# A change to a kernel

A Trainium2 kernel in Tile. Each change is traced through the code before it is run; then its result is given, and at the end why.

## The inputs

From the reference program:

~~~python
kernel_name = 'mk_xattn_ffn_d2_seqx_r4_1d689b'
~~~

The reference program's inputs, by name, type and shape:

~~~text
x: float32 [4, 1024, 256]
ctx_1024: float32 [4, 77, 256]
mask_BxSxS2_ff0: float32 [4, 1024, 77]
L0_xattn_Wq: float32 [256, 256]
L0_xattn_bq: float32 [256]
L0_xattn_Wk: float32 [256, 256]
L0_xattn_bk: float32 [256]
L0_xattn_Wv: float32 [256, 256]
L0_xattn_bv: float32 [256]
L0_xattn_Wo: float32 [256, 256]
L0_xattn_bo: float32 [256]
L0_ffn_proj_w: float32 [6, 256]
L0_ffn_anchors: float32 [6, 6]
L0_ffn_routing_temp: float32 []
L0_ffn_w1: float32 [6, 256, 128]
L0_ffn_w2: float32 [6, 128, 256]
L1_xattn_w_q: float32 [256, 256]
L1_xattn_w_kv: float32 [256, 32]
L1_xattn_w_concat: float32 [256, 256]
L1_ffn_w1: float32 [256, 1024]
L1_ffn_b1: float32 [1024]
L1_ffn_w2: float32 [1024, 256]
L1_ffn_b2: float32 [256]
~~~

## The kernel

This version passes the check below. Parts that the changes do not touch are left out, as marked.

~~~python
from contextlib import ExitStack
import concourse.bass as bass
import concourse.tile as tile
from concourse import mybir
from concourse.masks import make_identity
from concourse._compat import with_exitstack
F32 = mybir.dt.float32
F32R = mybir.dt.float32r
F16 = mybir.dt.float16
I32 = mybir.dt.int32
I16 = mybir.dt.int16
AF = mybir.ActivationFunctionType
ALU = mybir.AluOpType
AX = mybir.AxisListType
PSUM = bass.MemoryType.PSUM
DRAM = bass.MemoryType.DRAM
NB = 8
TB = 512
T = 77
MAGIC = 1.5 * 2.0 ** 15
PSB, EB, STB, QB, NUM, HL, XN = 3, 4, 4, 1, 2, 3, 1
KK, GB, HB, HLB, WB, LAG = 3, 3, 4, 4, 2, 2
def general(tc, x, ctxt, mask, Wq, bq, Wk, bk, Wv, bv, Wo, bo,
            proj_w, anchors, temp, f0w1, f0w2, w_q, w_kv, w_cat, f1w1, f1b1, f1w2, f1b2, out):
    nc = tc.nc
    V, S, G, PE, SP = nc.vector, nc.scalar, nc.gpsimd, nc.tensor, nc.sync
    es = ExitStack()
    wp = es.enter_context(tc.tile_pool(name="gen_w", bufs=1))
    p = es.enter_context(tc.tile_pool(name="gen", bufs=1))
    ps = es.enter_context(tc.tile_pool(name="gen_ps", bufs=1, space=PSUM))
# ... lines 31 to 33 left out
    id_ = wp.tile([128, 128], F32, name="g_id")
    make_identity(nc, id_)
    def bank(name, bufs=2):
        return ps.tile([128, 512], F32, name=name, tag="b", bufs=4)
    def rows(src, n, name):
        t = wp.tile([128, n], F32, name=name)
        SP.dma_start(out=t, in_=bass.AP(src.tensor, src.offset, [[0, 128], [1, n]]))
        return t
    def chunks(W, cols, name):
        t = wp.tile([128, W.shape[0] // 128, cols], F32, name=name)
        SP.dma_start(out=t, in_=W.rearrange("(c p) f -> p c f", p=128))
        return t
    def transposed(W, name):
        raw = p.tile([128, 2, 256], F32, name=name + "_r", tag="raw")
        SP.dma_start(out=raw, in_=W.rearrange("(c p) i -> p c i", p=128))
        t = wp.tile([128, 2, 256], F32, name=name)
        for i in range(2):
            pt = bank("g_wT")
            for o in range(2):
                PE.transpose(pt[:, o * 128:o * 128 + 128], raw[:, o, i * 128:i * 128 + 128], id_)
            V.tensor_copy(t[:, i, :], pt[:, 0:256])
        return t
# ... lines 56 to 59 left out
    for i in range(2):
        t = wp.tile([128, 2, 256], F32, name=f"g_kv{i}")
        for c in range(2):
            V.tensor_copy(t[:, c, :].rearrange("p (h d) -> p h d", d=16),
                          kvr[:, c, 16 * i:16 * i + 16][:, None, :].to_broadcast([128, 16, 16]))
        kv1.append(t)
    e1 = wp.tile([128, 2, 6, 128], F32, name="g_e1")
    for e in range(6):
# ... lines 68 to 72 left out
    an, tp = rows(anchors.rearrange("e d -> (e d)"), 36, "g_an"), rows(temp, 1, "g_tp")
    V.tensor_scalar(tp, tp, 0.1, None, ALU.max)
    V.reciprocal(tp, tp)
    V.tensor_scalar(tp, tp, 0.5, None, ALU.mult)
    pw = wp.tile([6, 256], F32, name="g_pw")
    SP.dma_start(out=pw, in_=proj_w)
    pj = wp.tile([128, 2, 6], F32, name="g_pj")
# ... lines 80 to 83 left out
    mlt = wp.tile([128, 6, 6], F32, name="g_mlt")
    G.memset(mlt, 1.0)
    G.affine_select(out=mlt, in_=mlt, compare_op=ALU.is_gt, fill=0.0, base=0, pattern=[[1, 6], [-1, 6]], channel_multiplier=0)
    thr = wp.tile([128, 6], F32, name="g_thr")
    for e in range(6):
        G.memset(thr[:, e:e + 1], float(e - 3))
    hm8 = wp.tile([128, 8], F32, name="g_hm8")
# ... lines 91 to 93 left out
    qtr = wp.tile([128, 1], F32, name="g_qtr")
    V.memset(qtr, 0.25)
    def norm(src):
        st = p.tile([128, 6], F32, name="g_st", tag="st")
        mv = p.tile([128, 2], F32, name="g_mv", tag="mv")
        V.bn_stats(st, src)
        V.bn_aggr(mv, st)
        v = p.tile([128, 1], F32, name="g_v", tag="v")
        y = p.tile([128, 1], F32, name="g_y", tag="y")
        t = p.tile([128, 1], F32, name="g_t", tag="t")
# ... lines 104 to 110 left out
        xn = p.tile([128, 256], F32, name="g_xn", tag="xn")
        V.tensor_scalar(xn, src, mv[:, 0:1], y[:, 0:1], ALU.subtract, ALU.mult)
        return turn(xn, 2)
    def turn(src, n, rows_=128):
        t = p.tile([128, n, 128], F32, name="g_T", tag=f"T{n}", bufs=2)
        for lo in range(0, n, 4):
            m = min(4, n - lo)
            pt = bank("g_Tp")
            for c in range(m):
                PE.transpose(pt[:, c * 128:c * 128 + rows_], src[:, (lo + c) * 128:(lo + c) * 128 + 128], id_[:rows_, :rows_])
            V.tensor_copy(t[:, lo:lo + m, 0:rows_], pt.rearrange("p (c r) -> p c r", r=128)[:, 0:m, 0:rows_])
        return t
    def product(o, xT, n, W):
        for c in range(n):
            PE.matmul(o, xT(c), W(c), start=(c == 0), stop=(c == n - 1))
    def attention(X, cT, it, wq, wk_, wv_, wo, bias, masked):
        xT = norm(X)
        q = p.tile([128, 256], F32, name="g_q", tag="q")
        pq = bank("g_pq")
        product(pq[:, 0:256], lambda c: xT[:, c, :], 2, lambda c: wq[:, c, :])
        k = p.tile([T, 256], F32, name="g_k", tag="k")
        pk = bank("g_pk")
        product(pk[0:T, 0:256], lambda c: cT[:, c, 0:T], 2, lambda c: wk_[:, c, :])
        v = p.tile([T, 256], F32, name="g_v2", tag="v2")
        pv = bank("g_pv")
        product(pv[0:T, 0:256], lambda c: cT[:, c, 0:T], 2, lambda c: wv_[:, c, :])
        if bias:
            V.tensor_tensor(q, pq[:, 0:256], bq_b, ALU.add)
            V.tensor_tensor(k, pk[0:T, 0:256], bk_b[0:T], ALU.add)
            V.tensor_tensor(v, pv[0:T, 0:256], bv_b[0:T], ALU.add)
        else:
            V.tensor_copy(q, pq[:, 0:256])
            V.tensor_copy(k, pk[0:T, 0:256])
# ... lines 144 to 146 left out
        s = p.tile([128, 16, T], F32, name="g_s", tag="s")
        if masked:
            mk = p.tile([128, T], F32, name="g_mk", tag="mk")
            SP.dma_start(out=mk, in_=mt[bass.ds(it, 1)].rearrange("o p k -> (o p) k"))
        for c in range(2):
            km = p.tile([128, 8, T], F32, name="g_km", tag="km")
            V.tensor_tensor(km, kT[:, c, 0:T][:, None, :].to_broadcast([128, 8, T]),
                            hm8[:, :, None].to_broadcast([128, 8, T]), ALU.mult)
            for j in range(2):
# ... lines 156 to 159 left out
                if masked:
                    V.scalar_tensor_tensor(o, pr, 0.25, mk[:, None, :].to_broadcast([128, 4, T]), ALU.mult, ALU.add)
                else:
                    V.tensor_scalar(o, pr, 0.25, None, ALU.mult)
        m = p.tile([128, 16], F32, name="g_m", tag="m")
        V.tensor_reduce(m, s, AX.X, ALU.max)
        V.tensor_tensor(s, s, m[:, :, None].to_broadcast([128, 16, T]), ALU.subtract)
        S.activation(s, s, AF.Exp)
        V.tensor_reduce(m, s, AX.X, ALU.add)
        V.reciprocal(m, m)
        V.tensor_tensor(s, s, m[:, :, None].to_broadcast([128, 16, T]), ALU.mult)
        po = bank("g_po")
        for h0 in range(0, 16, 4):
# ... lines 173 to 175 left out
            sT = p.tile([T, 512], F32, name="g_sT", tag="sT")
# ... lines 177 to 180 left out
        a = p.tile([128, 256], F32, name="g_a", tag="xn")
# ... lines 182 to 185 left out
        if bias:
            t = p.tile([128, 256], F32, name="g_ob", tag="q")
            V.tensor_tensor(t, pr[:, 0:256], bo_b, ALU.add)
            V.tensor_tensor(X, X, t, ALU.add)
        else:
            V.tensor_tensor(X, X, pr[:, 0:256], ALU.add)
    def experts(X):
# ... lines 193 to 195 left out
        q = p.tile([128, 6], F32, name="g_rq", tag="rq")
        S.activation(q, pz[:, 0:6], AF.Tanh, scale=1.0 / 0.3)
        A = p.tile([128, 6, 6], F32, name="g_rA", tag="rA")
        l, r1, r2, sel = (p.tile([128, 6], F32, name="g_r" + n, tag="r" + n) for n in ("l", "1", "2", "s"))
# ... lines 200 to 210 left out
        s = p.tile([128, 1], F32, name="g_rsum", tag="rsum")
# ... lines 212 to 216 left out
        for e in range(6):
            ph = bank("g_ph")
            product(ph[:, 0:128], lambda c: e1[:, c, e, :], 2, lambda c: xT[:, c, :])
            g = p.tile([128, 128], F32, name="g_g", tag="g")
            S.activation(g, ph[:, 0:128], AF.Gelu_apprx_tanh)
            po = bank("g_pe")
            PE.matmul(po[:, 0:256], g, e2[:, e, :], start=True, stop=True)
            V.scalar_tensor_tensor(X, po[:, 0:256], l[:, e:e + 1], X, ALU.mult, ALU.add)
    def fix(z, n):
        s = p.tile([128, n], F32, name="g_f1", tag="f1")
        r = p.tile([128, n], F32, name="g_f2", tag="f2")
        V.tensor_scalar(s, z, 0.0, None, ALU.is_ge)
        V.tensor_scalar(s, s, 65536.0, 32768.0, ALU.mult, ALU.subtract)
        V.tensor_tensor(r, z, s, ALU.add)
        V.tensor_tensor(r, r, s, ALU.subtract)
        V.tensor_tensor(r, r, z, ALU.subtract)
        V.tensor_tensor(s, z, z, ALU.mult)
        V.tensor_scalar(s, s, 2.0 ** 30, None, ALU.is_lt)
        V.tensor_tensor(r, r, s, ALU.mult)
        V.tensor_tensor(z, z, r, ALU.add)
    def piecewise(z, n):
        c = p.tile([128, n], F32, name="g_c", tag="c")
        V.tensor_scalar(c, z, 4.0, -4.0, ALU.min, ALU.max)
        k = p.tile([128, n], I16, name="g_ki", tag="ki")
        kl = p.tile([128, n], I16, name="g_kl", tag="kl")
        V.tensor_scalar(k, c, 256.0, None, ALU.mult)
        V.tensor_scalar(kl, k, -64, None, ALU.bitwise_and)
        V.tensor_scalar(k, k, 63, None, ALU.bitwise_and)
        g0 = p.tile([128, n], F32, name="g_g0", tag="f1")
        g1 = p.tile([128, n], F32, name="g_g1", tag="f2")
        S.activation(g0, kl, AF.Gelu, scale=1.0 / 256)
        S.activation(g1, kl, AF.Gelu, bias=qtr[:, 0:1], scale=1.0 / 256)
        V.tensor_tensor(g1, g1, g0, ALU.subtract)
        V.scalar_tensor_tensor(g1, k, 1.0 / 64, g1, ALU.mult, ALU.mult)
        V.tensor_tensor(g0, g0, g1, ALU.add)
        V.tensor_tensor(c, z, c, ALU.is_equal)
        V.tensor_tensor(g0, g0, c, ALU.mult)
        V.scalar_tensor_tensor(z, z, 4.0, z, ALU.is_gt, ALU.mult)
        V.tensor_tensor(z, z, g0, ALU.add)
    def dense(X):
        xT = norm(X)
        h = p.tile([128, 1024], F32, name="g_h", tag="h")
        for j in range(2):
            ph = bank("g_ph1")
            product(ph, lambda c: xT[:, c, :], 2, lambda c: u1[:, c, 512 * j:512 * j + 512])
            V.tensor_tensor(h[:, 512 * j:512 * j + 512], ph, b1[:, 512 * j:512 * j + 512], ALU.add)
        for j in range(2):
            z = h[:, 512 * j:512 * j + 512]
# ... lines 265 to 270 left out
        y = p.tile([128, 256], F32, name="g_yo", tag="xn")
# ... lines 272 to 274 left out
    with tc.For_i(0, 32, 1) as it:
        X = p.tile([128, 256], F32, name="g_X", tag="X")
        SP.dma_start(out=X, in_=xt[bass.ds(it, 1)].rearrange("o p d -> (o p) d"))
        cx = p.tile([T, 256], F32, name="g_cx", tag="cx")
        SP.dma_start(out=cx, in_=ctxt[bass.ds(it // 8, 1)].rearrange("o p d -> (o p) d"))
        cT = p.tile([128, 2, 128], F32, name="g_cT", tag="cT")
# ... lines 281 to 292 left out
):
    nc = tc.nc
    V, S, G, PE, SP = nc.vector, nc.scalar, nc.gpsimd, nc.tensor, nc.sync
    const = ctx.enter_context(tc.tile_pool(name="const", bufs=1))
    dr = ctx.enter_context(tc.tile_pool(name="dr", bufs=2, space=DRAM))
    work = ExitStack()
    ps = work.enter_context(tc.tile_pool(name="ps", bufs=1, space=PSUM))
    setup = ExitStack()
    su = setup.enter_context(tc.tile_pool(name="su", bufs=1))
    xf = x.rearrange("b n d -> (b n) d").rearrange("(t p) d -> p t d", p=128)
    of = out.rearrange("b n d -> (b n) d").rearrange("(t p) d -> p t d", p=128)
    def bank(name):
        return ps.tile([128, 512], F32, name=name, tag="b", bufs=PSB)
    ident = const.tile([128, 128], F32, name="ident")
    make_identity(nc, ident)
    xs = const.tile([128, 32, 256], F32, name="xs")
    bad = const.tile([128, 24], F32, name="bad")
    V.memset(bad, 0.0)
    def load_x(b):
        SP.dma_start(out=xs[:, 4 * b:4 * b + 4, :], in_=xf[:, 4 * b:4 * b + 4, :])
    def col_vec(src, n, name):
        t = const.tile([128, n], F32, name=name)
        SP.dma_start(out=t, in_=src.rearrange("(c p) -> p c", p=128))
        return t
    def row_bcast(src, parts, n, name, pool):
        t = pool.tile([parts, n], F32, name=name)
        SP.dma_start(out=t, in_=src[None, :].to_broadcast([parts, n]))
        return t
    PERM = [(0, 0, 0, 48), (0, 48, 192, 16), (0, 64, 48, 48), (0, 112, 208, 16),
            (1, 0, 96, 48), (1, 48, 224, 16), (1, 64, 144, 48), (1, 112, 240, 16)]
    def raw_of(W, name):
        raw = su.tile([128, 2, 256], F32, name=name + "_raw")
        SP.dma_start(out=raw, in_=W.rearrange("(c p) i -> p c i", p=128))
        return raw
    def turned(raw, name):
        for ic in range(2):
            pt = bank(name + "_pt")
            for oc in range(2):
                PE.transpose(pt[:, oc * 128:oc * 128 + 128], raw[:, oc, ic * 128:ic * 128 + 128], ident)
            yield ic, pt[:, 0:256]
    cx = su.tile([77, 4, 256], F32, name="cx")
    SP.dma_start(out=cx, in_=ctxt.rearrange("b t d -> t b d"))
    load_x(0)
    rawk, rawq, rawv = raw_of(Wk, "Wk"), raw_of(Wq, "Wq"), raw_of(Wv, "Wv")
    bkc = col_vec(bk, 2, "bkc")
    bqc = col_vec(bq, 2, "bqc")
    bv_b = row_bcast(bv, 77, 256, "bv_b", su)
    load_x(1)
    rawo = raw_of(Wo, "Wo")
    bo_b = row_bcast(bo, 128, 256, "bo_b", const)
    ctxT = const.tile([128, 2, 308], F32, name="ctxT")
# ... lines 344 to 348 left out
    WkT = su.tile([128, 2, 256], F32, name="WkT")
    for ic, pt in turned(rawk, "Wk"):
        S.copy(WkT[:, ic, :], pt)
    selneg = su.tile([16, 11, 128], F32, name="selneg")
# ... lines 353 to 360 left out
    Kst = [const.tile([112, 11, 128], F16, name=f"Kst{i}") for i in range(2)]
    Vst = [const.tile([128, 11, 64], F32, name=f"Vst{i}") for i in range(2)]
    Kmx = [const.tile([128, 2, 308], F16, name=f"Kmx{i}") for i in range(2)]
    ones = const.tile([128, 2], F32, name="ones")
    G.memset(ones, 1.0)
    dens = su.tile([128, 4], F32, name="dens")
    def rows_one(dst, lo, hi):
        G.tensor_copy(dst, ones[:, 0:1])
        G.affine_select(out=dst, in_=dst, compare_op=ALU.is_ge, fill=0.0, base=-lo,
                        pattern=[[0, 1]], channel_multiplier=1)
        G.affine_select(out=dst, in_=dst, compare_op=ALU.is_ge, fill=0.0, base=hi,
                        pattern=[[0, 1]], channel_multiplier=-1)
# ... lines 373 to 376 left out
    hm = const.tile([128, 4], F32, name="hm")
    hm2 = su.tile([128, 4], F32, name="hm2")
# ... lines 379 to 390 left out
    KV = {}
    def kv_k(L, pool, tag, WkT, bkc):
        KD = dr.tile([256, 3, 308], F16, name=f"KD{L}", tag="KD", bufs=2)
        KH = pool.tile([128, 2, 308], F16, name=f"KH{L}", **tag)
        KL = pool.tile([128, 2, 308], F16, name=f"KL{L}", **tag)
        for m in range(2):
# ... lines 397 to 399 left out
            kf = pool.tile([128, 308], F32, name="kf", **tag)
            if bkc is not None:
                V.tensor_scalar(kf, pk[:, 0:308], bkc[:, m:m + 1], 16.0, ALU.add, ALU.mult)
            else:
                V.tensor_scalar(kf, pk[:, 0:308], 16.0, None, ALU.mult)
            V.tensor_copy(KH[:, m, :], kf)
            V.tensor_tensor(KL[:, m, :], kf, KH[:, m, :], ALU.subtract)
            V.tensor_reduce(bad[:, 4 * L + m:4 * L + m + 1], kf, AX.X, ALU.max, apply_absolute_value=True)
        V.tensor_scalar(bad[:, 4 * L:4 * L + 2], bad[:, 4 * L:4 * L + 2], 16.0 * 24.0, None, ALU.is_ge)
        kv = KD.rearrange("(c p) s n -> p c s n", p=128)
# ... lines 410 to 413 left out
    def kv_v(L, pool, tag, WvT, bv_b):
        VD = dr.tile([4, 77, 256], F32, name=f"VD{L}", tag="VD", bufs=2)
        for b in range(4):
# ... lines 417 to 419 left out
            vs = pool.tile([77, 256], F32, name="vs", **tag)
            if bv_b is not None:
                V.tensor_tensor(vs, pv[0:77, 0:256], bv_b, ALU.add)
            else:
                V.tensor_copy(vs, pv[0:77, 0:256])
            SP.dma_start(out=VD[b], in_=vs)
        KV["V", L] = VD
    kv_k(0, su, {}, WkT, bkc)
    def split_T(raw, name, tag, scale):
        h = const.tile([128, 2, 256], F32R, name=name + "_h", tag=tag + "_h")
        l = const.tile([128, 2, 256], F32R, name=name + "_l", tag=tag + "_l")
        for ic, pt in turned(raw, name):
            S.activation(h[:, ic, :], pt, AF.Copy, scale=scale)
            V.scalar_tensor_tensor(l[:, ic, :], pt, scale, h[:, ic, :], ALU.mult, ALU.subtract)
        return h, l
    WA = {}
    V.tensor_scalar(bqc, bqc, 4.0, None, ALU.mult)
    WA["q", 0] = split_T(rawq, "Wq", "wq", 4.0)
    WvT = su.tile([128, 2, 256], F32, name="WvT")
# ... lines 439 to 441 left out
    rp = su.tile([128, 2, 256], F32, name="Wo_rp")
# ... lines 443 to 445 left out
    for c in range(2):
        sq = su.tile([128, 256], F32, name=f"sqq{c}")
        S.activation(sq, rawq[:, c, :], AF.Square)
        V.tensor_reduce(bad[:, 2 + c:3 + c], sq, AX.X, ALU.add)
    def norm_bad(dst, b, limit, scale, n):
        t = const.tile([128, n], F32, name="nbt", tag=f"nbt{n}")
        if b is None:
            V.tensor_scalar(dst, dst, (limit / 16.2 * scale) ** 2, None, ALU.is_ge)
            return
        u = const.tile([128, n], F32, name="nbu", tag=f"nbu{n}")
        V.tensor_scalar(t, b, -1.0, limit, ALU.mult, ALU.add)
        V.tensor_scalar(u, b, limit, None, ALU.add)
        V.tensor_tensor(t, t, u, ALU.min)
        V.tensor_scalar(t, t, 0.0, 1.0 / 16.2 * scale, ALU.max, ALU.mult)
        V.tensor_tensor(t, t, t, ALU.mult)
        V.tensor_tensor(dst, dst, t, ALU.is_ge)
    bqr = const.tile([128, 2], F32, name="bqr")
# ... lines 463 to 465 left out
    mp = work.enter_context(tc.tile_pool(name="mp", bufs=1))
    def mt(shape, dt, name, tag, bufs):
        return mp.tile(shape, dt, name=name, tag=tag, bufs=bufs)
    def parts(raws, h, l, scale=None):
        for load, reg in raws:
            sh = list(reg(h).shape)
            raw = mt(sh, F32, "raw", "kk", KK)
            load(raw)
            if scale:
                G.tensor_scalar(raw, raw, scale, None, ALU.mult)
            G.tensor_copy(reg(h), raw)
            G.tensor_tensor(reg(l), raw, reg(h), ALU.subtract)
            yield raw
    def pair(shape, name, tag):
        return tuple(const.tile(shape, F32R, name=f"{name}_{k}", tag=f"{tag}_{k}") for k in "hl")
    def run_all(g):
        for _ in g:
            pass
    def load_rows(W, rows, cols, name, tag):
        C = rows // 128
        h, l = pair([128, C, cols], name, tag)
        Wr = W.rearrange("(c p) f -> p c f", p=128)
        step, w = max(1, 512 // cols), min(512, cols)
        run_all(parts([(lambda raw, c=c, o=o: SP.dma_start(out=raw, in_=Wr[:, c:c + step, o:o + w]),
                        lambda t, c=c, o=o: t[:, c:c + step, o:o + w])
                       for o in range(0, cols, w) for c in range(0, C, step)], h, l))
        return h, l
    def one_row():
        one2 = const.tile([128, 2], F32R, name="one2")
        V.tensor_copy(one2, ones)
        return one2
    def square_sum(raws, widths):
# ... lines 498 to 505 left out
        for m in range(n // 128):
            for i, q in enumerate(sqs):
                PE.matmul(pn[:, 2 * m:2 * m + 2], q[:, m * 128:m * 128 + 128], WA["one2"], start=(i == 0), stop=(i == len(sqs) - 1))
        return pn[:, 0:2 * (n // 128)].rearrange("p (m k) -> p m k", k=2)[:, :, 0]
    def ln_xn(b, norm):
# ... lines 511 to 525 left out
        xn = mt([128, 4, 256], F32, "xn", "xn", XN)
        nm = mt([128, 4], F32, "nm", "nm", 3)
        if norm == "act":
            V.scalar_tensor_tensor(nm, mv[:, :, 0], -1.0, y, ALU.mult, ALU.mult)
        elif norm == "pool":
            V.tensor_scalar(nm, mv[:, :, 0], -1.0, None, ALU.mult)
        for t in range(4):
            src = xs[:, 4 * b + t, :]
            if norm == "act":
                S.activation(xn[:, t, :], src, AF.Identity, bias=nm[:, t:t + 1], scale=y[:, t:t + 1])
            elif norm == "pool":
                G.tensor_scalar(xn[:, t, :], src, nm[:, t:t + 1], y[:, t:t + 1], ALU.add, ALU.mult)
            else:
                V.tensor_scalar(xn[:, t, :], src, mv[:, t, 0:1], y[:, t:t + 1], ALU.subtract, ALU.mult)
        return xn
    def xT_of(xn):
        xh = mt([128, 2, 512], F32R, "xh", "hl_h", HL)
        xl = mt([128, 2, 512], F32R, "xl", "hl_l", HL)
        for c in range(2):
            pt = bank("xT_pt")
            for t in range(4):
                PE.transpose(pt[:, t * 128:t * 128 + 128], xn[:, t, c * 128:c * 128 + 128], ident)
            S.copy(xh[:, c, :], pt)
            V.tensor_tensor(xl[:, c, :], pt, xh[:, c, :], ALU.subtract)
        return xh, xl
    def mm3(o, Wh, Wl, xh, xl, n):
        k = 0
        for c in range(n):
            for a, b in ((Wh, xh), (Wl, xh), (Wh, xl)):
                PE.matmul(o, a(c), b(c), start=(k == 0), stop=(k == 3 * n - 1))
                k += 1
    R = {}
    def prep_batch(n):
        L, b = divmod(n, 4)
        K, Vt, M = Kst[n % 2], Vst[n % 2], Kmx[n % 2]
        KD, VD = KV["K", L], KV["V", L]
        KDf = KD.rearrange("r s n -> (r s) n")
        def src(row, n, c0, w):
            return bass.AP(KDf.tensor, KDf.offset + row * 308 + b * 77 + c0, [[308, 48], [144 * 308, n], [1, w]])
        KHb = mt([128, 2, 77], F16, "KHb", "KHb", 1)
        SP.dma_start(out=KHb, in_=KD.rearrange("(c p) s n -> p c s n", p=128)[:, :, 0, b * 77:b * 77 + 77])
        SP.dma_start(out=K[0:48, 0:5, 0:77], in_=src(0, 5, 0, 77))
        SP.dma_start(out=K[48:96, 0:5, 77:128], in_=src(48, 5, 0, 51))
        SP.dma_start(out=K[0:48, 6:11, 0:26], in_=src(48, 5, 51, 26))
        SP.dma_start(out=K[48:96, 6:11, 26:103], in_=src(96, 5, 0, 77))
        SP.dma_start(out=K[48:96, 5, 0:77], in_=KDf[720:768, b * 77:b * 77 + 77])
        Vv = VD[b]
        Vg = Vv[:, 0:240].rearrange("t (g r) -> t g r", r=48)
        SP.dma_start(out=Vt[0:77, 0:5, 0:16], in_=Vg[:, :, 0:16])
        SP.dma_start(out=Vt[77:128, 0:5, 16:32], in_=Vg[0:51, :, 16:32])
        SP.dma_start(out=Vt[0:26, 6:11, 16:32], in_=Vg[51:77, :, 16:32])
        SP.dma_start(out=Vt[26:103, 6:11, 32:48], in_=Vg[:, :, 32:48])
        SP.dma_start(out=Vt[0:77, 5, 16:32], in_=Vv[:, 240:256])
        for c in range(2):
            G.tensor_tensor(
                M[:, c, :].rearrange("p (j t) -> p j t", t=77),
                KHb[:, c, :][:, None, :].to_broadcast([128, 4, 77]),
                hm[:, :, None].to_broadcast([128, 4, 77]), ALU.mult)
    def s0(i):
        b = i % 8
        R["xn", i] = ln_xn(b, "pool")
        if i < 8:
            for t in range(4):
                G.tensor_tensor(xs[:, 4 * b + t, :], xs[:, 4 * b + t, :], bo_b, ALU.add)
    def s1a(i):
        R["xT", i] = xT_of(R.pop(("xn", i)))
    def s1b(i, m):
        WqH, WqL = WA["q", i // 8]
        xh, xl = R["xT", i]
        if m == 0:
            R["q", i] = mt([128, 2, 2, 512], F16, "q", "q", QB)
        q = R["q", i]
        pq = bank("pq")
        mm3(pq, lambda c: WqH[:, c, m * 128:m * 128 + 128], lambda c: WqL[:, c, m * 128:m * 128 + 128],
            lambda c: xh[:, c, :], lambda c: xl[:, c, :], 2)
        if i < 8:
            S.activation(q[:, m, 0, :], pq, AF.Identity, bias=bqc[:, m:m + 1])
            V.scalar_tensor_tensor(q[:, m, 1, :], pq, bqc[:, m:m + 1], q[:, m, 0, :], ALU.add, ALU.subtract)
        else:
            S.copy(q[:, m, 0, :], pq)
            V.tensor_tensor(q[:, m, 1, :], pq, q[:, m, 0, :], ALU.subtract)
        if m == 1:
            R.pop(("xT", i))
            qd = dr.tile([256, 3, 512], F16, name="qd", tag="qd", bufs=2)
            qv = qd.rearrange("(c p) s n -> p c s n", p=128)
            SP.dma_start(out=qv[:, :, 0:2, :], in_=q)
            SP.dma_start(out=qv[:, :, 2, :], in_=q[:, :, 0, :])
            st2, stA, stB = (mt([112, 4, 512], F16, n, "st", STB) for n in ("st2", "stA", "stB"))
            def rd(dst, row, step, n):
                SP.dma_start(out=dst, in_=bass.AP(qd.tensor, qd.offset + row * 512, [[512, 96], [step * 512, n], [1, 512]]))
            rd(st2[0:96, 0:2, :], 12 * 48, 96, 2)
            rd(st2[0:96, 2, :], 13 * 48, 0, 1)
            rd(stA[0:96], 0, 144, 4)
            rd(stB[0:96], 48, 144, 4)
            R["st", i] = st2, stA, stB
            R["mx", i] = mt([128, 4, 16], F32, "mx", "mx", 2)
    def s2(i, t):
        M = Kmx[(i // 2) % 2]
        mx = R["mx", i]
        for c in range(2):
            for j in range(2):
                pm = bank("pm")
                PE.matmul(pm[:, 0:308], R["q", i][64 * j:64 * j + 64, c, 0, t * 128:t * 128 + 128], M[64 * j:64 * j + 64, c, :], start=True, stop=True)
                V.tensor_reduce(mx[:, t, c * 8 + j * 4:c * 8 + j * 4 + 4], pm[:, 0:308].rearrange("p (h t) -> p h t", t=77), AX.X, ALU.max)
        if t == 3:
            pmT = bank("pmT")
            for k in range(4):
                PE.transpose(pmT[0:16, k * 128:k * 128 + 128], mx[:, k, :], ident)
            mT = mt([16, 512], F16, "mT", "mT", 1)
            S.activation(mT, pmT[0:16, :], AF.Copy, scale=1.0 / 16)
            for t_, n in zip(R["st", i], (3, 4, 4)):
                SP.dma_start(out=t_[96:112, 0:n], in_=mT[:, None, :].to_broadcast([16, n, 512]))
            R.pop(("q", i))
            R.pop(("mx", i))
    def s3_slots(i):
        K, Vt = Kst[(i // 2) % 2], Vst[(i // 2) % 2]
        order = [(g, k) for g in (2, 0, 1) for k in range(2)]
        E = {}
        def scores(g, k):
            st2, stA, stB = R["st", i]
            idx = (2 * g, 2 * g + 1) if k == 0 else ((6 + 2 * g, 7 + 2 * g) if g < 2 else (10,))
            es = []
            for j, n in enumerate(idx):
                sc = ps.tile([128, 512], F32, name="sc", tag="sc", bufs=2)
                e = mt([128, 512], F32, "e", "e", EB)
                PE.matmul(sc, K[:, n, :], (st2[:, (n - 4) % 4, :] if g == 2 else stA[:, n, :] if k == 0 else stB[:, n - 6, :]), start=True, stop=True)
                S.activation(e, sc, AF.Exp, scale=1.0 / 256)
                es.append(e)
            E[g, k] = es, idx
        def av(g, k):
            es, idx = E.pop((g, k))
            if k == 0:
                R["av", i] = ps.tile([128, 512], F32, name="av", tag="av", bufs=1)
            o = R["av", i]
            for j, n in enumerate(idx):
                PE.matmul(o[64 * j:64 * j + 64, :], Vt[:, n, :], es[j],
                          start=(k == 0), stop=(k == 1 or (g == 2 and j == 1)), skip_group_check=True)
            if k == 1:
                o = R.pop(("av", i))
                if g == 2:
                    R["dd", i] = dr.tile([8, 2, 512], F32, name="dd", tag="dd", bufs=2)
                    R["a2", i] = mt([128, 512], F32, "a2", "a2", 1)
                    S.copy(R["a2", i], o)
                    R["num", i] = mt([128, 2, 512], F32, "num", "num", NUM)
                    dd = R["dd", i]
                    SP.dma_start(out=dd[3], in_=R["a2", i][48:50])
                    SP.dma_start(out=dd[7], in_=R["a2", i][63:65])
                else:
                    num = R["num", i]
                    S.copy(num[:, g, :], o)
                if g == 1:
                    R.pop(("st", i))
                    tail(i)
        def unit(k):
            def f():
                if k < 6:
                    scores(*order[k])
                if k > 0:
                    av(*order[k - 1])
            return f
        return [unit(k) for k in range(7)]
    def tail(i):
        num, a2, dd = R["num", i], R.pop(("a2", i)), R.pop(("dd", i))
        SP.dma_start(out=dd[0:3], in_=num[48:51])
        SP.dma_start(out=dd[4:7], in_=num[112:115])
        rc = mt([128, 64], F32, "rc", "rc", 2)
        SP.dma_start(out=rc, in_=dd.rearrange("h c (j n) -> (h c j) n", n=64))
        R["rc", i] = rc
        for c, r, f in ((0, 48, 0), (0, 112, 16), (1, 48, 32), (1, 112, 80)):
            SP.dma_start(out=num[r:r + 16, c, :], in_=a2[f:f + 16, :])
    def tail2(i):
        rc = R.pop(("rc", i))
        V.reciprocal(rc, rc)
        rd = dr.tile([8, 2, 512], F32, name="rd", tag="rd", bufs=2)
        SP.dma_start(out=rd.rearrange("h c (j n) -> (h c j) n", n=64), in_=rc)
        rb = mt([128, 2, 512], F32, "rb", "rb", 1)
        SP.dma_start(out=rb, in_=bass.AP(rd.tensor, rd.offset, [[1024, 8], [0, 16], [1, 1024]]))
        R["rb", i] = rb
    def s4a(i):
        num, rb = R.pop(("num", i)), R.pop(("rb", i))
        ah = mt([128, 2, 512], F32R, "ah", "hl_h", HL)
        al = mt([128, 2, 512], F32R, "al", "hl_l", HL)
        for c in range(2):
            G.tensor_tensor(num[:, c, :], num[:, c, :], rb[:, c, :], ALU.mult)
            S.copy(ah[:, c, :], num[:, c, :])
            G.tensor_tensor(al[:, c, :], num[:, c, :], ah[:, c, :], ALU.subtract)
        R["a", i] = ah, al
    def s4b(i, tp):
        WoH, WoL = WA["o", i // 8]
        ah, al = R["a", i]
        b = i % 8
        po = bank("po")
        for k in range(2):
            t = 2 * tp + k
            mm3(po[:, k * 256:k * 256 + 256],
                lambda c: ah[:, c, t * 128:t * 128 + 128], lambda c: al[:, c, t * 128:t * 128 + 128],
                lambda c: WoH[:, c, :], lambda c: WoL[:, c, :], 2)
        xr = xs[:, 4 * b + 2 * tp:4 * b + 2 * tp + 2, :]
        V.tensor_tensor(xr, xr, po.rearrange("p (k d) -> p k d", k=2), ALU.add)
        if tp == 1:
            R.pop(("a", i))
    F = {}
    def router_a(j):
        xh, xl = F["xT", j]
        pz = bank("pz")
        mm3(pz, lambda c: F["ph"][:, c, :], lambda c: F["pl"][:, c, :], lambda c: xh[:, c, :], lambda c: xl[:, c, :], 2)
        zt = mt([6, 512], F32, "zt", "g", GB)
        S.activation(zt, pz[0:6, :], AF.Tanh, scale=1.0 / 0.3)
        pq = bank("pzT")
        for t in range(4):
            PE.transpose(pq[:, 6 * t:6 * t + 6], zt[:, t * 128:t * 128 + 128], ident[:6, :6])
        qs = mt([128, 4, 6], F32, "qs", "qs", 2)
        V.tensor_copy(qs, pq[:, 0:24].rearrange("p (t d) -> p t d", d=6))
        F["qs", j] = qs
    def router_b(j):
        qs = F.pop(("qs", j))
        A = mt([128, 4, 6, 6], F32, "rA", "rA", 1)
# ... lines 743 to 754 left out
        V.tensor_tensor(r1, r1, r2, ALU.subtract)
        sel = mt([128, 4, 6], F32, "rsel", "rsel", 2)
        V.tensor_tensor(sel, r1, F["thr"][:, None, :].to_broadcast([128, 4, 6]), ALU.is_lt)
        V.tensor_tensor(r2, sel, l, ALU.mult)
        s = mt([128, 4], F32, "rs", "rs", 2)
        V.tensor_reduce(s, r2, AX.X, ALU.add)
        V.scalar_tensor_tensor(l, s[:, :, None].to_broadcast([128, 4, 6]), -0.5, l, ALU.mult, ALU.add)
        th = mt([128, 4, 6], F32, "rth", "rth", 2)
        S.activation(th, l, AF.Tanh)
        V.tensor_scalar(th, th, 0.5, 0.5, ALU.mult, ALU.add)
        w = mt([128, 6, 4], F32, "rw", "rw", 2)
        V.tensor_tensor(w.rearrange("p e t -> p t e"), th, sel, ALU.mult)
        pw = bank("pwT")
        PE.transpose(pw[0:24, 0:128], w.rearrange("p e t -> p (e t)"), ident)
        wT = mt([24, 128], F32, "wT", "wT", 2)
        V.tensor_copy(wT, pw[0:24, 0:128])
        wd = dr.tile([24, 128], F32, name="wd", tag="wd", bufs=3)
        SP.dma_start(out=wd, in_=wT)
        F["wd", j] = wd
    def gates(j, ep):
        t = mt([128, 2, 512], F32, "wb", "wb", WB)
        wd = F["wd", j]
        SP.dma_start(out=t, in_=bass.AP(wd.tensor, wd.offset + 1024 * ep, [[0, 128], [1, 1024]]))
        F["wb", j, ep] = t
    def h0(j, e):
        w1h, w1l = F["w1", 0]
        xh, xl = F["xT", j]
        ph = bank("ph")
        mm3(ph, lambda c: w1h[:, c, e, :], lambda c: w1l[:, c, e, :], lambda c: xh[:, c, :], lambda c: xl[:, c, :], 2)
        g = mt([128, 512], F32, "g", "g", GB)
        S.activation(g, ph, AF.Gelu_apprx_tanh)
        (G if e % 3 == 2 else V).tensor_tensor(g, g, F["wb", j, e // 2][:, e % 2, :], ALU.mult)
        a = mt([128, 512], F32R, "h_h", "h", HB)
        l = mt([128, 512], F32R, "h_l", "hl", HLB)
        S.copy(a, g)
        (G if e % 3 == 1 else V).tensor_tensor(l, g, a, ALU.subtract)
        F["h", j, e] = a, l
    def acc_of(j):
        return [ps.tile([128, 512], F32, name="acc", tag="acc", bufs=2) for _ in range(2)]
    def o0(j, e):
        w2h, w2l = F["w2", 0]
        a, l = F.pop(("h", j, e))
        if e == 0:
            F["acc", j] = acc_of(j)
        for tp in range(2):
            for k in range(2):
                t = 2 * tp + k
                o = F["acc", j][tp][:, k * 256:k * 256 + 256]
                for n, (p, w) in enumerate(((a, w2h), (l, w2h), (a, w2l))):
                    PE.matmul(o, p[:, t * 128:t * 128 + 128], w[:, e, :], start=(e == 0 and n == 0 and k == 0),
                              stop=(e == 5 and n == 2), skip_group_check=True)
        if e == 5:
            for tp, po in enumerate(F.pop(("acc", j))):
                xr = xs[:, 4 * (j % 8) + 2 * tp:4 * (j % 8) + 2 * tp + 2, :]
                V.tensor_tensor(xr, xr, po.rearrange("p (k d) -> p k d", k=2), ALU.add)
    def h1(j, f):
        w1h, w1l = F["w1", 1]
        xh, xl = F["xT", j]
        ph = bank("ph1")
        mm3(ph, lambda c: w1h[:, c, f * 128:f * 128 + 128], lambda c: w1l[:, c, f * 128:f * 128 + 128],
            lambda c: xh[:, c, :], lambda c: xl[:, c, :], 2)
        kk = mt([128, 2, 512], I16, "kk", "kk", KK)
        k, kl = kk[:, 0, :], kk[:, 1, :]
        S.activation(k, ph, AF.Identity, bias=F["b1"][:, f:f + 1], scale=256.0)
        V.tensor_scalar(kl, k, -64, None, ALU.bitwise_and)
        V.tensor_scalar(k, k, 63, None, ALU.bitwise_and)
        g0 = mt([128, 512], F32, "g0", "g", GB)
        g1 = mt([128, 512], F32, "g1", "hl", HLB)
        S.activation(g0, kl, AF.Gelu, scale=1.0 / 256)
        S.activation(g1, kl, AF.Gelu, bias=F["qtr"][:, 0:1], scale=1.0 / 256)
        G.tensor_tensor(g1, g1, g0, ALU.subtract)
        V.scalar_tensor_tensor(g1, k, 1.0 / 64, g1, ALU.mult, ALU.mult)
        (G if f % 2 else V).tensor_tensor(g0, g0, g1, ALU.add)
        y = mt([128, 512], F32R, "y", "h", HB)
        V.tensor_scalar(y, g0, MAGIC, MAGIC, ALU.add, ALU.subtract)
        F["h", j, f] = y
    def o1(j, f):
        w2h, w2l = F["w2", 1]
        y = F.pop(("h", j, f))
        if f == 0:
            F["acc", j] = acc_of(j)
        for tp in range(2):
            if f == 0:
                PE.matmul(F["acc", j][tp], F["one"], F["b2"], start=True, stop=False, skip_group_check=True)
            for k in range(2):
                t = 2 * tp + k
                o = F["acc", j][tp][:, k * 256:k * 256 + 256]
                for n, w in enumerate((w2h, w2l)):
                    PE.matmul(o, y[:, t * 128:t * 128 + 128], w[:, f, :], start=False, stop=(f == 7 and n == 1), skip_group_check=True)
        if f == 7:
            for tp, po in enumerate(F.pop(("acc", j))):
                r = mt([128, 512], F32, "r", "g", GB)
                S.activation(r, po, AF.Identity, bias=F["mg"][:, 0:1])
                t0 = 4 * (j % 8) + 2 * tp
                xr = xs[:, t0:t0 + 2, :]
                V.scalar_tensor_tensor(xr, r.rearrange("p (k d) -> p k d", k=2), MAGIC, xr, ALU.subtract, ALU.add)
                SP.dma_start(out=of[:, t0:t0 + 2, :], in_=xr)
    granules = [(j, e) for j in range(16) for e in range(6 if j < 8 else 8)]
    first = {}
    for n, (j, e) in enumerate(granules):
        first.setdefault(j, n)
    def granule(n):
        if n < len(granules):
            j, e = granules[n]
            if j < 8:
                h0(j, e)
                if e == 1:
                    gates(j, 2)
            else:
                h1(j, e)
        m = n - LAG
        if m >= 0:
            j, e = granules[m]
            (o0 if j < 8 else o1)(j, e)
    def prologue(j):
        def ln():
            F["xn", j] = ln_xn(j % 8, "act")
        def xt():
            F["xT", j] = xT_of(F.pop(("xn", j)))
        r = [ln, xt]
        if j < 8:
            r += [lambda: router_a(j), lambda: router_b(j), lambda: [gates(j, ep) for ep in range(2)]]
        return r
    def load_f0w1():
        h, l = pair([128, 2, 6, 128], "f0w1", "fw1")
        run_all(parts([(lambda raw, e=e: [SP.dma_start(out=raw[:, :, k, :], in_=f0w1[e + k].rearrange("(c p) h -> p c h", p=128)) for k in range(2)],
                        lambda t, e=e: t[:, :, e:e + 2, :]) for e in range(0, 6, 2)], h, l))
        F["w1", 0] = h, l
    def load_f0w2():
        F["w2", 0] = load_rows(f0w2.rearrange("e h d -> (e h) d"), 768, 256, "f0w2", "fw2")
    def load_router():
        pw = mt([6, 256], F32, "pw", "mT", 1)
        SP.dma_start(out=pw, in_=proj_w)
        ph = const.tile([128, 2, 128], F32R, name="pjh")
        pl = const.tile([128, 2, 128], F32R, name="pjl")
        G.memset(ph.bitcast(F32), 0.0)
        G.memset(pl.bitcast(F32), 0.0)
        for c in range(2):
            pt = bank("pj_pt")
            PE.transpose(pt[:, 0:6], pw[:, c * 128:c * 128 + 128], ident[:6, :6])
            V.tensor_copy(ph[:, c, 0:6], pt[:, 0:6])
            V.tensor_tensor(pl[:, c, 0:6], pt[:, 0:6], ph[:, c, 0:6], ALU.subtract)
        an = const.tile([128, 36], F32, name="an")
        SP.dma_start(out=an, in_=anchors.rearrange("e d -> (e d)")[None, :].to_broadcast([128, 36]))
        tp = const.tile([128, 1], F32, name="tp")
        SP.dma_start(out=tp, in_=bass.AP(temp.tensor, temp.offset, [[0, 128], [1, 1]]))
        V.tensor_scalar(tp, tp, 0.1, None, ALU.max)
        V.reciprocal(tp, tp)
        V.tensor_scalar(tp, tp, 0.5, None, ALU.mult)
        mlt = const.tile([128, 6, 6], F32, name="mlt")
        G.memset(mlt, 1.0)
        G.affine_select(out=mlt, in_=mlt, compare_op=ALU.is_gt, fill=0.0, base=0, pattern=[[1, 6], [-1, 6]], channel_multiplier=0)
        thr = const.tile([128, 6], F32, name="thr")
        for e in range(6):
            G.memset(thr[:, e:e + 1], float(e - 3))
        F.update(ph=ph, pl=pl, an=an, tp=tp, mlt=mlt, thr=thr)
    def load_kv1():
        kvr = mt([128, 2, 32], F32, "kvr", "rc", 2)
        SP.dma_start(out=kvr, in_=w_kv.rearrange("(c p) f -> p c f", p=128))
        kvw = []
        for i in range(2):
            dst = mt([128, 2, 256], F32, f"kvw{i}", "kk", KK)
            kvw.append(dst)
            for c in range(2):
                G.tensor_copy(dst[:, c, :].rearrange("p (h d) -> p h d", d=16),
                              kvr[:, c, 16 * i:16 * i + 16][:, None, :].to_broadcast([128, 16, 16]))
        kv_k(1, mp, dict(tag="e", bufs=EB), kvw[0], None)
        kv_v(1, mp, dict(tag="e", bufs=EB), kvw[1], None)
    def load_wq1():
        WA["one2"] = one_row()
        h, l = pair([128, 2, 256], "wq1", "wq")
        for raw in parts([(lambda raw: SP.dma_start(out=raw, in_=w_q.rearrange("(c p) f -> p c f", p=128)), lambda t: t)], h, l, 4.0):
            V.tensor_copy(bad[:, 6:8], square_sum([raw], 256))
            norm_bad(bad[:, 6:8], None, 32.0, 4.0, 2)
        WA["q", 1] = h, l
    def load_wo1():
        h, l = pair([128, 2, 256], "wc1", "wo")
        run_all(parts([(lambda raw: [SP.dma_start(out=raw[r:r + m, pc, :], in_=w_cat[f:f + m, :]) for pc, r, f, m in PERM], lambda t: t)], h, l))
        WA["o", 1] = h, l
    def load_f1w1():
# ... lines 935 to 943 left out
        b1s = const.tile([128, 8], F32, name="b1s")
        V.tensor_scalar(b1s, b1, 256.0, None, ALU.mult)
        qtr = const.tile([128, 1], F32, name="qtr")
        V.memset(qtr, 0.25)
        mg = const.tile([128, 1], F32, name="mg")
        V.memset(mg, MAGIC)
        F.update(b1=b1s, qtr=qtr, mg=mg)
    def load_f1w2():
        F["w2", 1] = load_rows(f1w2, 1024, 256, "f1w2", "fw2")
    def load_b2():
        b2r = mt([33, 512], F32, "b2r", "g", GB)
        b2t = const.tile([33, 512], F32R, name="b2t")
        one = const.tile([33, 128], F32R, name="one")
        of1 = mt([33, 128], F32, "of1", "hl", HLB)
        V.memset(of1, 1.0)
        V.tensor_copy(one, of1)
        V.memset(b2r, 0.0)
        for r in (0, 32):
            SP.dma_start(out=b2r[r:r + 1, :], in_=bass.AP(f1b2.tensor, f1b2.offset, [[0, 1], [0, 2], [1, 256]]))
        V.tensor_copy(b2t, b2r)
        V.tensor_tensor(b2t[32:33], b2r[32:33], b2t[32:33], ALU.subtract)
        F.update(one=one, b2=b2t)
    def check_mask():
        mv = mask.rearrange("b n t -> (b n t)").rearrange("(p k) -> p k", p=128)
        for k in range(3):
            n = min(1024, 2464 - 1024 * k)
            t = mt([128, 1024], F32, "mk", "wb", WB)
            SP.dma_start(out=t[:, 0:n], in_=mv[:, 1024 * k:1024 * k + n])
            V.tensor_reduce(bad[:, 16 + k:17 + k], t[:, 0:n], AX.X, ALU.max, apply_absolute_value=True)
        V.tensor_scalar(bad[:, 16:19], bad[:, 16:19], 0.0, None, ALU.not_equal)
    def make_flag():
        m = const.tile([128, 1], F32, name="badm")
        V.tensor_reduce(m, bad, AX.X, ALU.max)
        pf = bank("pf")
        PE.transpose(pf[0:1, 0:128], m, ident)
        f = const.tile([1, 1], F32, name="flag")
        V.tensor_reduce(f, pf[0:1, 0:128], AX.X, ALU.max)
        fi = const.tile([1, 1], I32, name="flagi")
        V.tensor_scalar(fi, f, 0.0, None, ALU.not_equal)
        F["flag"] = fi
    LATER = {-1: [lambda: load_x(2)], 0: [load_f0w1, lambda: load_x(3)], 1: [load_router, load_f0w2, lambda: load_x(4)],
             2: [lambda: load_x(5), check_mask], 3: [lambda: load_x(6)], 4: [lambda: load_x(7)], 5: [load_kv1], 6: [load_wq1], 8: [load_wo1, load_b2],
             10: [load_f1w1, load_f1w2], 14: [make_flag]}
    def merged(a, f):
        n = len(a) + len(f)
        ia = jf = 0
        for k in range(n):
            if jf >= len(f) or (ia < len(a) and ia * len(f) <= jf * len(a)):
                a[ia]()
                ia += 1
            else:
                f[jf]()
                jf += 1
    prep_batch(0)
    s0(0)
    s1a(0)
    s1b(0, 0)
    s1b(0, 1)
    s0(1)
    for t in range(4):
        s2(0, t)
    for f in LATER.get(-1, ()):
        f()
    for s in range(0, 19):
        side = [[] for _ in range(7)]
        if s + 1 < 16:
            side[0].append(lambda: s1a(s + 1))
            side[1].append(lambda: s1b(s + 1, 0))
            side[2].append(lambda: s1b(s + 1, 1))
            for t in range(4):
                side[3 + t].append(lambda t=t: s2(s + 1, t))
        if s + 2 < 16:
            side[4].append(lambda: s0(s + 2))
        if 0 <= s - 1 < 16:
            side[1].append(lambda: tail2(s - 1))
            side[3].append(lambda: s4a(s - 1))
            side[4].append(lambda: s4b(s - 1, 0))
            side[5].append(lambda: s4b(s - 1, 1))
        A = []
        main = s3_slots(s) if s < 16 else []
        for k in range(7):
            if main:
                A.append(main[k])
            A += side[k]
        fl = []
        j = s - 3
        if 0 <= j < 16:
            fl = [lambda n=n: granule(n) for n in range(first[j], first[j] + (6 if j < 8 else 8))]
        pl = prologue(s - 2) if 0 <= s - 2 < 16 else []
        fm = []
        for k in range(max(len(fl), len(pl) + 1)):
            if k < len(fl):
                fm.append(fl[k])
            if 1 <= k <= len(pl):
                fm.append(pl[k - 1])
        merged(A, fm)
        for f in LATER.get(s, ()):
            f()
        if s % 2 == 1 and (s + 3) // 2 < 8:
            prep_batch((s + 3) // 2)
        if s == 0:
            prep_batch(1)
    for n in range(len(granules), len(granules) + LAG):
        granule(n)
    flag = F["flag"]
    work.close()
    rv = nc.values_load(flag, min_val=0, max_val=1, skip_runtime_bounds_check_because="it is 0 or 1")
    with tc.If(rv != 0):
        general(tc, x, ctxt, mask, Wq, bq, Wk, bk, Wv, bv, Wo, bo,
                proj_w, anchors, temp, f0w1, f0w2, w_q, w_kv, w_cat, f1w1, f1b1, f1w2, f1b2, out)
_INS = ['x', 'ctx_1024', 'mask_BxSxS2_ff0', 'L0_xattn_Wq', 'L0_xattn_bq', 'L0_xattn_Wk', 'L0_xattn_bk', 'L0_xattn_Wv',
        'L0_xattn_bv', 'L0_xattn_Wo', 'L0_xattn_bo', 'L0_ffn_proj_w', 'L0_ffn_anchors', 'L0_ffn_routing_temp',
        'L0_ffn_w1', 'L0_ffn_w2', 'L1_xattn_w_q', 'L1_xattn_w_kv', 'L1_xattn_w_concat', 'L1_ffn_w1', 'L1_ffn_b1',
        'L1_ffn_w2', 'L1_ffn_b2']
_OUTS = [((4, 1024, 256), 'float32')]
def kernel(**inputs):
    import numpy as _np
    import concourse.bacc as _bacc
    import concourse.tile as _tile
    from concourse import mybir as _mybir
    from concourse.bass_utils import run_bass_kernel_spmd as _run
    nc = _bacc.Bacc("TRN2", target_bir_lowering=False, num_devices=1)
    arrays, args = {}, []
    for name in _INS:
        a = _np.ascontiguousarray(inputs[name])
        if a.ndim == 0:
            a = a.reshape(1)
        arrays[f"in_{name}_dram"] = a
        args.append(nc.dram_tensor(f"in_{name}_dram", a.shape, _mybir.dt.from_np(a.dtype), kind="ExternalInput").ap())
    for i, (shape, dtype) in enumerate(_OUTS):
        dt = _mybir.dt.from_np(_np.dtype(dtype))
        args.append(nc.dram_tensor(f"out_{i}_dram", shape, dt, kind="ExternalOutput").ap())
    with _tile.TileContext(nc, schedule_with_timeline_sim=True) as tc:
        block_kernel(tc, *args)
    r = _run(nc, [arrays], core_ids=[0])
    got = tuple(r.results[0][f"out_{i}_dram"] for i in range(len(_OUTS)))
    return got[0]
~~~

## The check

Each version is built for the chip and then run in the instruction-level simulator with its race detector on. The run must end, and the outputs must be finite and agree with the reference within bounds. A version can fail by a data race, a semaphore race, a deadlock, NaN or inf, wrong values, a read of memory that it has not written, or a refusal by the build. The simulator fills memory that was never written with NaN and refuses most reads of bytes that still belong to an earlier tile. Tile gives a tile its slot at its first write; tiles of one tag take their slots in the order in which the code first writes them, while other ready work may be reordered; a deadlock over slots is found when the kernel is built.

## Change 1, to the kernel above

~~~diff
--- before.py
+++ after.py
@@ -554,6 +554,12 @@
             for a, b in ((Wh, xh), (Wl, xh), (Wh, xl)):
                 PE.matmul(o, a(c), b(c), start=(k == 0), stop=(k == 3 * n - 1))
                 k += 1
+    last_table = [None]
+    def table(ins):
+        if last_table[0] is not None:
+            tc.add_manual_dep(ins.ins, last_table[0].ins.name,
+                              mybir.DependencyInfo(mybir.DependencyClass.NoSync, mybir.DependencyReason.DATA))
+        last_table[0] = ins
     R = {}
     def prep_batch(n):
         L, b = divmod(n, 4)
@@ -649,7 +655,7 @@
                 sc = ps.tile([128, 512], F32, name="sc", tag="sc", bufs=2)
                 e = mt([128, 512], F32, "e", "e", EB)
                 PE.matmul(sc, K[:, n, :], (st2[:, (n - 4) % 4, :] if g == 2 else stA[:, n, :] if k == 0 else stB[:, n - 6, :]), start=True, stop=True)
-                S.activation(e, sc, AF.Exp, scale=1.0 / 256)
+                table(S.activation(e, sc, AF.Exp, scale=1.0 / 256))
                 es.append(e)
             E[g, k] = es, idx
         def av(g, k):
@@ -782,7 +788,7 @@
         ph = bank("ph")
         mm3(ph, lambda c: w1h[:, c, e, :], lambda c: w1l[:, c, e, :], lambda c: xh[:, c, :], lambda c: xl[:, c, :], 2)
         g = mt([128, 512], F32, "g", "g", GB)
-        S.activation(g, ph, AF.Gelu_apprx_tanh)
+        table(S.activation(g, ph, AF.Gelu_apprx_tanh))
         (G if e % 3 == 2 else V).tensor_tensor(g, g, F["wb", j, e // 2][:, e % 2, :], ALU.mult)
         a = mt([128, 512], F32R, "h_h", "h", HB)
         l = mt([128, 512], F32R, "h_l", "hl", HLB)
@@ -820,8 +826,8 @@
         V.tensor_scalar(k, k, 63, None, ALU.bitwise_and)
         g0 = mt([128, 512], F32, "g0", "g", GB)
         g1 = mt([128, 512], F32, "g1", "hl", HLB)
-        S.activation(g0, kl, AF.Gelu, scale=1.0 / 256)
-        S.activation(g1, kl, AF.Gelu, bias=F["qtr"][:, 0:1], scale=1.0 / 256)
+        table(S.activation(g0, kl, AF.Gelu, scale=1.0 / 256))
+        table(S.activation(g1, kl, AF.Gelu, bias=F["qtr"][:, 0:1], scale=1.0 / 256))
         G.tensor_tensor(g1, g1, g0, ALU.subtract)
         V.scalar_tensor_tensor(g1, k, 1.0 / 64, g1, ALU.mult, ALU.mult)
         (G if f % 2 else V).tensor_tensor(g0, g0, g1, ALU.add)
@@ -981,9 +987,9 @@
         fi = const.tile([1, 1], I32, name="flagi")
         V.tensor_scalar(fi, f, 0.0, None, ALU.not_equal)
         F["flag"] = fi
-    LATER = {-1: [lambda: load_x(2)], 0: [load_f0w1, lambda: load_x(3)], 1: [load_router, load_f0w2, lambda: load_x(4)],
-             2: [lambda: load_x(5), check_mask], 3: [lambda: load_x(6)], 4: [lambda: load_x(7)], 5: [load_kv1], 6: [load_wq1], 8: [load_wo1, load_b2],
-             10: [load_f1w1, load_f1w2], 14: [make_flag]}
+    LATER = {-1: [lambda: load_x(2)], 0: [load_f0w1, lambda: load_x(3), load_router], 1: [load_f0w2, lambda: load_x(4), check_mask],
+             2: [lambda: load_x(5)], 3: [lambda: load_x(6)], 4: [lambda: load_x(7)], 5: [load_kv1], 6: [load_wq1], 8: [load_wo1, load_b2],
+             9: [load_f1w1, load_f1w2], 13: [make_flag]}
     def merged(a, f):
         n = len(a) + len(f)
         ia = jf = 0
@@ -1004,39 +1010,36 @@
         s2(0, t)
     for f in LATER.get(-1, ()):
         f()
-    for s in range(0, 19):
+    for s in range(0, 18):
         side = [[] for _ in range(7)]
         if s + 1 < 16:
             side[0].append(lambda: s1a(s + 1))
-            side[1].append(lambda: s1b(s + 1, 0))
-            side[2].append(lambda: s1b(s + 1, 1))
-            for t in range(4):
-                side[3 + t].append(lambda t=t: s2(s + 1, t))
-        if s + 2 < 16:
-            side[4].append(lambda: s0(s + 2))
+            side[2].append(lambda: s1b(s + 1, 0))
+            side[4].append(lambda: s1b(s + 1, 1))
         if 0 <= s - 1 < 16:
-            side[1].append(lambda: tail2(s - 1))
-            side[3].append(lambda: s4a(s - 1))
-            side[4].append(lambda: s4b(s - 1, 0))
-            side[5].append(lambda: s4b(s - 1, 1))
-        A = []
+            side[1].append(lambda: s4b(s - 1, 0))
+            side[3].append(lambda: s4b(s - 1, 1))
         main = s3_slots(s) if s < 16 else []
         for k in range(7):
             if main:
-                A.append(main[k])
-            A += side[k]
-        fl = []
-        j = s - 3
-        if 0 <= j < 16:
-            fl = [lambda n=n: granule(n) for n in range(first[j], first[j] + (6 if j < 8 else 8))]
-        pl = prologue(s - 2) if 0 <= s - 2 < 16 else []
-        fm = []
-        for k in range(max(len(fl), len(pl) + 1)):
-            if k < len(fl):
-                fm.append(fl[k])
-            if 1 <= k <= len(pl):
-                fm.append(pl[k - 1])
-        merged(A, fm)
+                main[k]()
+            for f in side[k]:
+                f()
+        j = s - 2
+        fl = [lambda n=n: granule(n) for n in range(first[j], first[j] + (6 if j < 8 else 8))] if 0 <= j < 16 else []
+        A = []
+        if s + 1 < 16:
+            A += [lambda t=t: s2(s + 1, t) for t in range(4)]
+        if s < 16:
+            A.insert(2, lambda: tail2(s))
+        pl = prologue(s - 1) if 0 <= s - 1 < 16 else []
+        A += pl[:2]
+        if s + 2 < 16:
+            A.append(lambda: s0(s + 2))
+        A += pl[2:]
+        if s < 16:
+            A.insert(max(0, len(A) - 2), lambda: s4a(s))
+        merged(A, fl)
         for f in LATER.get(s, ()):
             f()
         if s % 2 == 1 and (s + 3) // 2 < 8:
~~~

### Trace

1. The hunks, in order.
 - `table(ins)` is new: a NoSync edge from each chained ScalarE instruction to the previous one.
 - The Exp in `scores`, the Gelu in `h0` and both Gelus in `h1` are chained. Operands are unchanged.
 - `LATER`: `load_router` moves from 1 to 0, `check_mask` 2 to 1, `load_f1w1`/`load_f1w2` 10 to 9, `make_flag` 14 to 13.
 - The step loop runs 18 trips, with j = s-2 and `prologue(s-1)`. `s4b(s-1)` goes between main units. `tail2(s)` and `s4a(s)` move into step s, and s2 and s0 move after the main units. Tags concerned: `hl_h`, `hl_l`, `xn`, `st`, `q`, `num`, `rb`, `wb`, `kk`, `fw1`, `fw2`.

2. Edge direction. Is the edge reversed? `tc.add_manual_dep(ins.ins, last_table[0].ins.name, ...)` has the later instruction first and the earlier name second. `issue_after` likewise draws an edge to the earlier instruction from each later one, so the chain is program order on one engine. ScalarE is strict FIFO per the Trainium skill's page "TensorE: Matmul & The Clock Gate", so a NoSync edge suits an order inside that engine. The call omits the `reason=` that the documented call carries. Whether it has a default is not shown, so it stays a small risk.

3. Definitions at s=0. Before the loop, `s0(1)` leaves R["xn",1] and `s2(0,t)` finishes q(0). Main unit 0 runs, then s1a(1). s1b(1,0) follows unit 2, and s1b(1,1) follows unit 4. Unit 6 runs `av(1,1)`, which calls `tail(0)` and sets R["rc",0]. A starts as four s2(1,t), and `A.insert(2, ...)` puts tail2(0) third. s0(2) makes six entries, and s4a(0) goes in at index 4, after tail2. s0(2) reads batch 2, loaded at LATER -1. All names exist when read.

4. s=1. s4b(0,·) reads R["a",0] from step 0. A is s2, s2, tail2, s2, s2, ln(0), xt(0), s0(3), router_a(0), router_b(0), gates. Its length is 11, so s4a(1) lands at index 9, after tail2. `router_a(0)` needs F["ph"], which is set by `load_router` at LATER 0. `load_f0w2` at LATER 1 precedes the first o0 at s=2. `load_f0w1` at LATER 0 precedes h0(0,0). The move of the router closes this place.

5. The last steps. At s=14 there is no s0; A is four s2, tail2, ln, xt, and s4a(14) goes in at 5. At s=15 A is tail2(15), ln(14), xt(14), with s4a(15) inserted at 1, still after tail2. At s=16, s4b(15) precedes prologue(15), with granules of j=14. At s=17 the granules of j=15 run, and the final LAG loop drains two. All 16 batches of both layers are covered.

6. `xn` has one slot (XN=1). Could ln and s0 block each other? In step s, s1a(s+1) consumes R["xn",s+1] at the front. ln(s-1) then takes the slot and xt(s-1) reads it, and s0(s+2) comes after because `A += pl[:2]` precedes `A.append(lambda: s0(s + 2))`. At most one is live.

7. `hl_h`/`hl_l` have three slots. Step s opens with a(s-1) and F xT(s-2); s1a(s+1) makes three. s4b(s-1,1) frees a, and s1b(s+1,1) frees xT(s+1). Then F xT(s-1) and a(s) bring three with F xT(s-2), whose last h runs in this step. At step s+1 that slot serves s1a(s+2). The count is exactly three and every wait is for an earlier reader.

8. `st` has four slots with three tiles a batch. s1b(s+1,1) follows unit 4. st2(s) is last read in unit 1 (n=10 gives index 2) and stA(s) in unit 4 (g=1, k=0). So st2, stA and stB of s+1 take the spare slot, st2(s)'s and stA(s)'s. The one `q` slot is free because s2(s,3) ran in step s-1. `num` and `rb` are consumed by s4a(s) in their own step.

9. `wb` has four slots. In step s the tiles (j,0) and (j,1) exist, (j,2) comes at e=1, and gates(j+1) is the last of A. With 12 entries against 6 granules, the last A entry needs jf >= 6, so all six h0 precede it. The mask tiles at LATER 1 find two free slots, and the third waits for a `V.tensor_reduce` already issued.

10. Shared weights. `wq` is rewritten after step 6, where s1b(7) ends. `wo` is rewritten after step 8, where s4b(7) ends. `fw1` is rewritten after step 9, where h0(7,5) is the last reader. `fw2` is different: with LAG=2, o0(7,4) and o0(7,5) are issued in step 10, after `load_f1w2` in the code. Does this close a cycle with the new chain?

11. Following it: the copy into the new `fw2` tile waits until o0(7,5) has read the old one. The raws hold the three `kk` slots, so h1(8,0) and h1(8,1) stop at their `kk` tile, holding two of the three `b` banks. o0(7,5) needs the `h`/`hl` tiles of (7,5), written in step 9, and the open acc pair; no `b` bank and no `kk`. Its Gelu is earlier in the chain than Gelu(8,0). The Exps of step 10 are also before Gelu(8,0), since main is issued before `merged`. Thus o0(7,5) proceeds, `fw2` is released, and the raws drain. No chained instruction depends on a later one.

12. Values and state in place. ln(s-1) reads xs after s4b(s-1) in the same step. s0(8) at s=6 reads batch 0, whose o0(0,5) was issued at s=3. prep_batch(2) after s=1 writes Kst[0]/Kmx[0], last read by scores(1) and s2(1); s2(4) first uses it at s=3. `load_kv1` (LATER 5) precedes prep_batch(4). `load_wq1` at 6 serves s1b(8) at s=7, and `load_wo1` at 8 serves s4b(8) at s=9.

13. `make_flag` at 13 follows all printed writers of `bad` in `LATER`: masks at 1, L1 keys at 5, `w_q` norms at 6. `load_f1w1` lies partly in left-out lines, but it runs at 9. The loads `load_b2` (8) and `load_f1w1` (9) precede h1(8,0) at s=10. No new tile exists, so SBUF and PSUM totals do not grow; PSUM stays 3+2+1+2 = 8 banks.

14. Weighing. No access was found without a producer before it, and no slot wait turns on itself. The riskiest place is the `fw2` reuse under the Exp/Gelu chain; it is closed by o0(7,5) needing only acc and `h`/`hl` tiles from step 9. What remains is the `add_manual_dep` call without `reason` and the left-out lines. The forecast is that the version passes.

Verdict before the run: it passes the check (chance of passing: 80 in 100).

### Result

The version passed the check.

## Why change 1 passed

A near version deadlocked:

~~~text
DeadlockException: Deadlock detected!
Tile xn_1056 (needed by I-1059, InstActivation from kernel.py::535) is waiting for a slot of tag 'xn' (without tag= or offset=, a tile's tag is its name) of pool 'mp' (bufs=1); all of that tag's slots are held by xn_1017.
If the tiles on a line above must be live at the same time, raise bufs= for their tag or give some of them another tag.
  line 1078, in kernel: with _tile.TileContext(nc, schedule_with_timeline_sim=True) as tc:
~~~

From that version to this one:

~~~diff
--- before.py
+++ after.py
@@ -1033,8 +1033,9 @@
         if s < 16:
             A.insert(2, lambda: tail2(s))
+        pl = prologue(s - 1) if 0 <= s - 1 < 16 else []
+        A += pl[:2]
         if s + 2 < 16:
             A.append(lambda: s0(s + 2))
-        if 0 <= s - 1 < 16:
-            A += prologue(s - 1)
+        A += pl[2:]
         if s < 16:
             A.insert(max(0, len(A) - 2), lambda: s4a(s))
~~~

The tightest place is the `xn` tag, which has one slot (XN=1) and two users in a step: `s0(s + 2)`, whose tile is read only by `s1a(s+2)` at the front of the next step, and `ln` of `prologue(s - 1)`, whose tile `xt` reads at once.

The near version appended `s0(s + 2)` before the prologue. Its message shows `xn_1056`, wanted by an InstActivation (the `norm == "act"` write, so the `ln` side), waiting while `xn_1017` holds the only slot. That holder is likely the tile of `s0`. It is freed only by the transposes of `s1a`. Their `xT_pt` bank and `xh`/`xl` tiles are first written in code after those of `xt(s-1)`, which need `ln`. The first writes of one tag keep code order, so the wait closes on itself. The message names only the `xn` wait; the other edges are read from the code.

Here `A += pl[:2]` places `ln` and `xt` before `A.append(lambda: s0(s + 2))`, and `s1a(s+1)` has drained the slot at the step's front. `merged` keeps the order of `A`. The deciding rule, slots taken in code order of first writes, comes from the stated rules of the check.

On a chip. No chip run of this version is shown, and a pass in the simulator leaves that open.

The trace in hindsight. Step 6 decided it: it put `ln` and `xt` before `s0` and found one live `xn` tile at a time, the order the near version lacked. It did not follow the reverse order to its deadlock. Step 9 is false in its slot counts: the line `KK, GB, HB, HLB, WB, LAG = 3, 3, 4, 4, 2, 2` gives `wb` two slots, not four. At LATER 1 `gates(0, 0)` and `gates(0, 1)` come first in the code and take both, so the mask tiles find none free and wait for the `h0` reads of batch 0 in step 2. Those reads need no mask tile and, of tag `wb`, only tiles that come before the masks in the code, so no wait closes on itself, and the order in step 9 (all six `h0` before the next `gates`) still holds. Recounts of steps 3 to 5, 7 and 8 agree, including the four `st` slots, as do the 12 entries of `A` against 6 granules in step 9. The result settles the doubt of step 2 over `add_manual_dep` without `reason`, and the slot order of `fw2` and `kk` in step 11, as far as build and simulator go. Step 13 left part of `load_f1w1` unseen.

To carry over. When stages are reordered in a software-pipelined Tile kernel, check for each one-slot tag that a tile read only in the next step is first written after every tile that is written and read within this step.
